# A change to a kernel

A Trainium2 kernel in Tile for eight cores. Each change is traced through the code before it is run; then its result is given, and at the end why.

## The inputs

From the reference program:

~~~python
kernel_name = 'mk_prb_d2_jaxref_r8_69645a'
~~~

The reference program's inputs, by name, type and shape, before any split over the cores:

~~~text
L0_attn_x: bfloat16 [4, 256, 512]
L0_attn_Wq: bfloat16 [512, 512]
L0_attn_Wk: bfloat16 [128, 512]
L0_attn_Wv: bfloat16 [128, 512]
L0_attn_Wo: bfloat16 [512, 512]
L0_ffn_W1: bfloat16 [512, 2048]
L0_ffn_fc1_bias: bfloat16 [2048]
L0_ffn_W2: bfloat16 [2048, 512]
L0_ffn_fc2_bias: bfloat16 [512]
L1_attn_w_qkv: bfloat16 [768, 512]
L1_attn_b_qkv: bfloat16 [768]
L1_attn_w_dense: bfloat16 [512, 512]
L1_attn_b_dense: bfloat16 [512]
L1_ffn_w12: bfloat16 [1024, 512]
L1_ffn_b12: bfloat16 [1024]
L1_ffn_w3: bfloat16 [512, 512]
L1_ffn_b3: bfloat16 [512]
~~~

## The kernel

This version passes the check below.

~~~python
import numpy as np
import ml_dtypes
import concourse.bass as bass
from concourse import mybir
BF = mybir.dt.bfloat16
F32 = mybir.dt.float32
I32 = mybir.dt.int32
ACTF = mybir.ActivationFunctionType
ALU = mybir.AluOpType
AX = mybir.AxisListType
GROUPS = [list(range(8))]
NEG = -1e30
Q2_MAX, K2_MAX = 1024.0, 81.0
Q1_MAX, K1_SUM_MAX = 16.0, 324.0
def input_shard_spec():
    all8 = ("core_a", "core_b", "hbm")
    return {
        "L0_attn_x": (("core_a", "core_b"), None, None),
        "L0_attn_Wo": (all8, None),
        "L0_ffn_W1": (None, "hbm"),
        "L0_ffn_fc1_bias": ("hbm",),
        "L0_ffn_W2": ("hbm", None),
        "L1_attn_w_qkv": (all8, None),
        "L1_attn_w_dense": (all8, None),
        "L1_ffn_w12": (all8, None),
        "L1_ffn_w3": (all8, None),
    }
def _tables():
    bf = ml_dtypes.bfloat16
    ident = np.eye(128, dtype=np.float32)
    i = np.arange(128)
    m = np.where(i[:, None] >= i[None, :], 0.0, NEG).astype(np.float32)
    consts = np.concatenate([ident, m, m.T], axis=1).astype(bf)
    inv = 1.0 / (1000000.0 ** (np.arange(0, 16, 2, dtype=np.float32) / 16))
    ang = np.outer(np.arange(256, dtype=np.float32), inv.astype(np.float32))
    emb = np.concatenate([ang, ang], axis=-1)
    sin = np.sin(emb)
    sin[:, 0:8] *= -1.0
    pen = np.where(np.arange(256) < 128, NEG, 0.0)[:, None]
    rope = np.concatenate([np.cos(emb), sin, pen, pen == 0], axis=1).astype(bf)
    return consts, rope
def kernel(tc, ins, outs):
    nc = tc.nc
    consts_np, rope_np = _tables()
    consts_d = nc.inline_tensor(consts_np, name="kconsts")
    rope_d = nc.inline_tensor(rope_np, name="krope")
    with (
        tc.sbuf_pool(name="sb", bufs=1) as sb,
        tc.sbuf_pool(name="wk", bufs=2) as wk,
        tc.psum_pool(name="big", bufs=2) as pbig,
        tc.psum_pool(name="sml", bufs=4) as psml,
        tc.manual_schedule(),
    ):
        _kernel(tc, nc, ins, outs, consts_d, rope_d, sb, wk, pbig, psml)
def _kernel(tc, nc, ins, outs, consts_d, rope_d, sb, wk, pbig, psml):
    V, A, G, PE = nc.vector, nc.scalar, nc.gpsimd, nc.tensor
    def PB(dt=F32, n=512):
        return pbig.tile([128, 2, n], dt, name="pb", tag="pb")
    def PS(dt=F32, n=512):
        return psml.tile([128, n], dt, name="ps", tag="ps")
    def PM(dt=BF, n=512):
        return PS(dt, n)
    def mm(out, lhsT, rhs, start, stop):
        return PE.matmul(out, lhsT=lhsT, rhs=rhs, start=start, stop=stop, skip_group_check=True)
    def T(name, shape, dt=BF):
        return sb.tile(shape, dt, name=name)
    A.preload_act_table_set("natural_log_exp_and_others")
    x_nat = T("x_nat", [128, 2, 512])
    consts = T("consts", [128, 128])
    wkv = T("wkv", [128, 2, 512])
    wq = T("wq", [128, 4, 512])
    x_d = ins["L0_attn_x"][:].rearrange("b t d -> (b t) d")
    nc.sync.dma_start(out=x_nat[:, 0, :], in_=x_d[0:128, :])
    nc.scalar.dma_start(out=x_nat[:, 1, :], in_=x_d[128:256, :])
    nc.sync.dma_start(out=consts[:], in_=consts_d[:, 0:128])
    nc.scalar.dma_start(out=wkv[:, 0, :], in_=ins["L0_attn_Wk"][:, :])
    nc.sync.dma_start(out=wkv[:, 1, :], in_=ins["L0_attn_Wv"][:, :])
    wo = T("wo", [64, 512])
    nc.sync.dma_start(out=wo[:], in_=ins["L0_attn_Wo"][:, :])
    w1qkv = T("w1qkv", [96, 512])
    nc.sync.dma_start(out=w1qkv[:], in_=ins["L1_attn_w_qkv"][:, :])
    nc.scalar.dma_start(out=wq[:], in_=ins["L0_attn_Wq"][:, :].rearrange("(c p) d -> p c d", p=128))
    zero = T("zero", [128, 512])
    V.memset(zero[:], 0.0)
    eps = T("eps", [128, 1], F32)
    V.memset(eps[:], 1e-5)
    ones = T("ones", [128, 128])
    V.memset(ones[:], 1.0)
    W1 = T("W1", [128, 4, 1024])
    def load_w1(c):
        nc.sync.dma_start(
            out=W1[:, :, c * 512:(c + 1) * 512],
            in_=ins["L0_ffn_W1"][:, c * 512:(c + 1) * 512].rearrange("(k p) f -> p k f", p=128))
    brow = T("brow", [8, 2, 128])
    nc.sync.dma_start(out=brow[:, 0, :], in_=ins["L0_ffn_fc1_bias"][:].rearrange("(t p) -> t p", p=128))
    load_w1(0)
    load_w1(1)
    w12 = T("w12", [128, 512])
    nc.sync.dma_start(out=w12[:], in_=ins["L1_ffn_w12"][:, :])
    w3 = T("w3", [64, 512])
    nc.sync.dma_start(out=w3[:], in_=ins["L1_ffn_w3"][:, :])
    wd = T("wd", [64, 512])
    nc.sync.dma_start(out=wd[:], in_=ins["L1_attn_w_dense"][:, :])
    W2 = T("W2", [128, 8, 512])
    nc.sync.dma_start(out=W2[:], in_=ins["L0_ffn_W2"][:, :].rearrange("(k p) f -> p k f", p=128))
    nc.sync.dma_start(out=brow[:, 1, :], in_=ins["L1_ffn_b12"][:].rearrange("(t p) -> t p", p=128))
    brs = T("brs", [128, 768])
    e0 = T("e0", [128, 128])
    V.memset(e0[:], 0.0)
    V.memset(e0[0:1, :], 1.0)
    tris = T("tris", [128, 256])
    nc.sync.dma_start(out=tris[:], in_=consts_d[:, 128:384])
    pid = nc.partition_id()
    r = pid % 2
    peer = (pid // 2) * 2 + (1 - r)
    rope = T("rope", [128, 34])
    nc.sync.dma_start(out=rope[:], in_=rope_d[bass.ds(r * 128, 128), :])
    ident = consts[:, 0:128]
    tri = tris[:, 0:128]
    triT = tris[:, 128:256]
    def warm(n):
        pw = PM(F32, 256)
        for _ in range(2 * n):
            mm(pw[:], zero[:, 0:128], zero[:, 0:256], True, True)
    warm(8)
    qn = [T(f"qn{l}", [128, 2, 544]) for l in range(2)]
    kn = [T(f"kn{l}", [128, 2, 2, 4, 32]) for l in range(2)]
    vas = [T(f"va{l}", [128, 2, 8, 48]) for l in range(2)]
    oms = [T(f"om{l}", [128, 2, 48]) for l in range(2)]
    def permute(dst, src):
        G.tensor_copy(dst[:].rearrange("p (s a g e) -> p s a g e", s=2, a=2, g=4),
                      src[:].rearrange("p (s g a e) -> p s a g e", s=2, a=2, g=4))
    wop = T("wop", [64, 512])
    wdp = T("wdp", [64, 512])
    send1 = T("send1", [128, 640])
    every1 = T("every1", [128, 8, 640])
    send2 = T("send2", [128, 1024])
    every2 = T("every2", [128, 8, 1024])
    for l in range(2):
        G.memset(kn[l][:], 0.0)
        G.memset(qn[l][:], 0.0)
        G.memset(vas[l][:], 0.0)
        G.memset(oms[l][:], 0.0)
        G.memset(oms[l][:, :, 16:32], 1.0)
        if l == 0:
            permute(wop, wo)
            G.memset(brs[:], 0.0)
    permute(wdp, wd)
    bb = T("bb", [128, 3, 512])
    for j, nm in enumerate(["L0_ffn_fc2_bias", "L1_attn_b_dense", "L1_ffn_b3"]):
        nc.sync.dma_start(out=bb[:, j, :], in_=ins[nm][:].unsqueeze(0).to_broadcast([128, 512]))
    nc.sync.dma_start(out=brs[0:1, :], in_=ins["L1_attn_b_qkv"][:].unsqueeze(0))
    def qslot(l, s):
        return qn[l][:, s, 0:512].rearrange("p (i g d) -> p i g d", i=4, g=4)
    def rsqrt_cols(var, out):
        lv = wk.tile([128, out.shape[1]], F32, name="lv")
        A.activation(lv[:], var, ACTF.Ln, bias=eps[:])
        A.activation(out, lv[:], ACTF.Exp, scale=-0.5)
    def allgather(dst, src):
        with tc.collective(replica_groups=GROUPS, shared_outs=[dst], sems=1) as cc:
            (recv,) = cc.sems
            inc = cc.remote_dma_broadcast_einops(dst, src, remote_sem=recv, repeat="R p f -> S p R f")
            cc.wait_inc(recv, inc, acquire=[dst])
    st = T("ln_st", [128, 2, 6], F32)
    mv = T("ln_mv", [128, 2, 2], F32)
    for t in range(2):
        V.bn_stats(st[:, t, :], x_nat[:, t, :])
    for t in range(2):
        V.bn_aggr(mv[:, t, :], st[:, t, :])
    rs = T("rs", [128, 2], F32)
    rsqrt_cols(mv[:, :, 1], rs[:])
    A.preload_act_table_set("gelu_apprx_tanh_and_others")
    xn = T("xn0", [128, 2, 512])
    for t in range(2):
        V.tensor_scalar(xn[:, t, :], x_nat[:, t, :], mv[:, t, 0:1], rs[:, t:t + 1], ALU.subtract, ALU.mult)
    wkvT = T("wkvT", [128, 4, 256])
    wqT = T("wqT", [128, 4, 512])
    wkv_ps = [PM(), PM()]
    for j in range(2):
        for k in range(4):
            PE.transpose(wkv_ps[j][:, k * 128:(k + 1) * 128], wkv[:, j, k * 128:(k + 1) * 128], ident)
    V.tensor_copy(wkvT[:, :, 0:128], wkv_ps[0][:].rearrange("p (k o) -> p k o", k=4))
    A.copy(wkvT[:, :, 128:256], wkv_ps[1][:].rearrange("p (k o) -> p k o", k=4))
    def prep1():
        pt = PS(BF, 640)
        for k in range(4):
            PE.transpose(pt[:, k * 160 + 64:k * 160 + 160], w1qkv[:, k * 128:(k + 1) * 128], ident[0:96, 0:96])
        for k in range(4):
            PE.transpose(pt[:, k * 160:k * 160 + 64], wop[:, k * 128:(k + 1) * 128], ident[0:64, 0:64])
        V.tensor_copy(send1[:], pt[:])
    def prep2():
        pt = PS(BF, 1024)
        for k in range(4):
            PE.transpose(pt[:, k * 128:(k + 1) * 128], w12[:, k * 128:(k + 1) * 128], ident)
        for k in range(4):
            PE.transpose(pt[:, 512 + k * 64:512 + (k + 1) * 64], w3[:, k * 128:(k + 1) * 128], ident[0:64, 0:64])
        for k in range(4):
            PE.transpose(pt[:, 768 + k * 64:768 + (k + 1) * 64], wdp[:, k * 128:(k + 1) * 128], ident[0:64, 0:64])
        V.tensor_copy(send2[:], pt[:])
    xnT = T("xnT", [128, 4, 2, 128])
    for t in range(2):
        pt = PM()
        for k in range(4):
            PE.transpose(pt[:, k * 128:(k + 1) * 128], xn[:, t, k * 128:(k + 1) * 128], ident)
        slot = r if t == 0 else 1 - r
        V.tensor_copy(xnT[:, :, bass.ds(slot, 1), :].rearrange("p k a t -> p k (a t)"),
                      pt[:].rearrange("p (k t) -> p k t", k=4))
    va0, va1 = vas
    nr = T("nr", [128, 48], F32)
    def norms(ps, j, sc):
        sq = T(f"sq{j}", [128, 16, 16], F32)
        A.activation(sq[:].rearrange("p h d -> p (h d)"), ps[:], ACTF.Square, scale=sc)
        sqs.append((sq, j))
    sqs = []
    def reduce_norms():
        sq, j = sqs.pop(0)
        V.tensor_reduce(nr[:, j * 16:(j + 1) * 16], sq[:], AX.X, ALU.add)
    def kproj0():
        pk = PM(F32, 256)
        for t in range(2):
            for k in range(4):
                mm(pk[:, t * 128:(t + 1) * 128], xnT[:, k, t, :], wkvT[:, k, 0:128], k == 0, k == 3)
        V.tensor_copy(kn[0][:, :, :, :, 0:16].rearrange("p t s g d -> p t (s g) d"),
                      pk[:].rearrange("p (t g d) -> p t g d", t=2, g=8))
        norms(pk, 2, (Q2_MAX / K2_MAX) ** 0.5)
    def vproj0():
        pv = PM(F32, 256)
        for t in range(2):
            for k in range(4):
                mm(pv[:, t * 128:(t + 1) * 128], xnT[:, k, t, :], wkvT[:, k, 128:256], k == 0, k == 3)
        V.tensor_copy(va0[:, :, :, 16:32], pv[:].rearrange("p (t g d) -> p t g d", t=2, g=8))
    def qproj0(s):
        pq = PM(F32, 256)
        for k in range(4):
            mm(pq[:], xnT[:, k, 0, :], wqT[:, k, s * 256:(s + 1) * 256], k == 0, k == 3)
        V.tensor_copy(qslot(0, s)[:, :, :, 0:16].rearrange("p i g d -> p g i d"),
                      pq[:].rearrange("p (g i d) -> p g i d", g=4, i=4))
        norms(pq, s, 1.0)
    qTt = [T(f"qT{l}", [128, 2, 4, 128]) for l in range(2)]
    def q_T(l, s, eng):
        pt = PM(BF)
        for i in range(4):
            PE.transpose(pt[:, i * 128:(i + 1) * 128], qn[l][:, s, i * 128:(i + 1) * 128], ident)
        eng(qTt[l][:, s], pt[:].rearrange("p (i t) -> p i t", i=4))
    def k_T(l, slots, dst, eng):
        pt = PM(BF, len(slots) * 256)
        for a, t in enumerate(slots):
            for s in range(2):
                c = (a * 2 + s) * 128
                PE.transpose(pt[:, c:c + 128], kn[l][:, t, s].rearrange("p g d -> p (g d)"), ident)
        eng(dst, pt[:].rearrange("p (a s t) -> p a s t", a=len(slots), s=2))
    kTs = [T(f"kT{l}", [128, 2, 2, 128]) for l in range(2)]
    kT0, kT1 = kTs
    bcf = T("bcf", [128, 8], F32)
    hT = T("hT", [128, 8, 256])
    def ffn_up(*tiles):
        for a in tiles:
            ps = PM(F32, 256)[:]
            for k in range(4):
                mm(ps, W1[:, k, a * 128:(a + 1) * 128], xnT[:, k, :, :].rearrange("p t c -> p (t c)"), k == 0, k == 3)
            A.activation(hT[:, a, :], ps, ACTF.Gelu_apprx_tanh, bias=bcf[:, a:a + 1])
    fsend = T("fsend", [128, 2])
    every_f = T("every_f", [128, 8, 2])
    safe = T("safe", [128, 1], F32)
    def check0():
        big = wk.tile([128, 1], F32, name="big")
        V.tensor_reduce(big[:], nr[:], AX.X, ALU.max)
        V.tensor_scalar(fsend[:, 0:1], big[:], Q2_MAX, None, ALU.is_gt)
    def all_safe(out, bad):
        ps = PM(F32, 8)
        mm(ps[:, 0:1], ones[:], bad, True, True)
        V.tensor_scalar(out, ps[:, 0:1], 0.5, None, ALU.is_lt)
    badk = T("badk", [128, 1])
    def check1():
        big = wk.tile([128, 1], F32, name="big1")
        V.tensor_reduce(big[:], qn[1][:].rearrange("p s (h d) -> p (s h) d", d=32)[:, :, 0:16], AX.XY, ALU.max,
                        apply_absolute_value=True)
        V.scalar_tensor_tensor(fsend[:, 1:2], big[:], Q1_MAX, badk[:], ALU.is_gt, ALU.add)
        allgather(every_f[:], fsend[:])
    def any_bad():
        ps = PM(F32, 16)
        mm(ps[0:1, 0:16], ones[:, 0:1], every_f[:].rearrange("p r c -> p (r c)"), True, True)
        tot = T("tot", [1, 1], F32)
        V.tensor_reduce(tot[:], ps[0:1, 0:16], AX.X, ALU.max)
        fl = T("fl", [1, 1], I32)
        V.tensor_scalar(fl[:], tot[:], 0.5, None, ALU.is_gt)
        return nc.values_load(fl[0:1, 0:1], min_val=0, max_val=1)
    def AV(l, n, po=None, pz=None, last=False):
        s = n // 2
        PT = PT_of(l)
        if last:
            zz, oo = PM(F32, 128)[:], PM(F32, 128)[:]
        else:
            p = PM(F32, 256)
            zz, oo = p[:, 0:128], p[:, 128:256]
        for what, out in ((1, zz), (0, oo)):
            for kt in range(2):
                for par in range(2):
                    cols = slice(16 - 16 * par, 48 - 16 * par)
                    for g in range(4):
                        w = vas[l][:, kt, s * 4 + g, cols] if what == 0 else oms[l][:, kt, cols]
                        mm(out[g * 32:g * 32 + 32, :], w, PT(n, kt, g, par), kt + par == 0, kt + par == 2)
        rz = wk.tile([128, 128], F32, name="rz")
        V.reciprocal(rz[:], zz)
        V.tensor_tensor(ctxT[l][:, n, :], oo, rz[:], ALU.mult)
    def outproj(ps, l, every, ks):
        for k in ks:
            mm(ps[:], ctxT[l][:, k, :], every(k), l == 1 and k == 0, k == 3)
    ctxT = [T(f"ctxT{l}", [128, 4, 128]) for l in range(2)]
    PT0 = [T(f"PT0_{s}", [128, 2, 4, 2, 256]) for s in range(2)]
    PT1 = T("PT1", [128, 2, 4, 2, 256])
    PTs = T("PTs", [128, 2, 4, 512])
    qTs = [[qTt[l][:, s] for s in range(2)] for l in range(2)]
    scale = [0.25, 1.0 / 16]
    def PT_of(l):
        def f(n, kt, g, par):
            if l == 1 and n < 2:
                return PTs[:, kt, g, (n * 2 + par) * 128:(n * 2 + par + 1) * 128]
            t = PT0[n // 2] if l == 0 else PT1
            return t[:, n % 2, g, kt, par * 128:(par + 1) * 128]
        return f
    def probs(l, n, gp):
        s, ip = n // 2, n % 2
        pb = PB()
        if l == 1:
            for gg in range(2):
                mm(pb[:, gg, 0:256].rearrange("p (a k) -> p a k", a=2), ident,
                   triT.unsqueeze(1).to_broadcast([128, 2, 128]), True, False)
        for kt in range(2):
            for gg in range(2):
                rows = slice(32 * (gp * 2 + gg), 32 * (gp * 2 + gg) + 32)
                mm(pb[:, gg, kt * 256:(kt + 1) * 256], kTs[l][rows, kt, s, :],
                   qTs[l][s][rows, ip * 2:ip * 2 + 2, :].rearrange("p i q -> p (i q)"), l == 0 or kt == 1, True)
        dst = PT0[s] if l == 0 else PT1
        A.activation(dst[:, ip, gp * 2:gp * 2 + 2, :, :].rearrange("p g k q -> p g (k q)"), pb[:], ACTF.Exp,
                     scale=scale[l])
    def true_max(l):
        for s in range(2):
            for g in range(4):
                rows = slice(32 * g, 32 * g + 32)
                pb = PB()
                for i in range(4):
                    for kt in range(2):
                        out = pb[:, i // 2, (i % 2) * 256 + kt * 128:(i % 2) * 256 + (kt + 1) * 128]
                        if l == 1:
                            mm(out, ident, tri if kt == 0 else rope[:, 32:33].to_broadcast([128, 128]), True, False)
                        mm(out, qTs[l][s][rows, i, :], kTs[l][rows, kt, s, :], l == 0, True)
                nm = wk.tile([128, 4], F32, name="nm")
                V.tensor_reduce(nm[:], pb[:].rearrange("p a (b k) -> p (a b) k", b=2), AX.X, ALU.max, negate=True)
                nms = wk.tile([128, 4], F32, name="nms")
                V.tensor_scalar(nms[:], nm[:], scale[l], None, ALU.mult)
                P = wk.tile([128, 4, 256], BF, name="P")
                for i in range(4):
                    A.activation(P[:, i, :], pb[:, i // 2, (i % 2) * 256:(i % 2) * 256 + 256], ACTF.Exp,
                                 bias=nms[:, i:i + 1], scale=scale[l])
                pt = PB(BF)
                for i in range(4):
                    for kt in range(2):
                        PE.transpose(pt[:, kt, i * 128:(i + 1) * 128], P[:, i, kt * 128:(kt + 1) * 128], ident)
                for kt in range(2):
                    if l == 1 and s == 0:
                        V.tensor_copy(PTs[:, kt, g, :], pt[:, kt, :])
                    else:
                        dst = PT0[s] if l == 0 else PT1
                        V.tensor_copy(dst[:, :, g, kt, :], pt[:, kt, :].rearrange("p (a c) -> p a c", a=2))
            for ip in range(2):
                AV(l, s * 2 + ip)
    ysend = T("ysend", [128, 512])
    every_y = T("every_y", [128, 8, 512])
    def ffn_down(ps, col, a0, a1, stop=True):
        for a in range(a0, a1):
            mm(ps[:], hT[:, a, col:col + 128], W2[:, a, :], a == 0, a == 7 and stop)
    xb = T("xb", [128, 512], F32)
    G.tensor_tensor(xb[:], x_nat[:, bass.ds(r, 1), :].rearrange("p a f -> p (a f)"), bb[:, 0, :], ALU.add)
    b1 = T("b1", [128, 512], F32)
    G.tensor_tensor(b1[:], bb[:, 1, :], bb[:, 2, :], ALU.add)
    for kk in range(2):
        pt = PB(BF)
        for k2 in range(2):
            for c in range(4):
                k = kk * 2 + k2
                PE.transpose(pt[:, k2, c * 128:(c + 1) * 128], wq[:, c, k * 128:(k + 1) * 128], ident)
        (A.copy if kk == 0 else V.tensor_copy)(wqT[:, kk * 2:kk * 2 + 2, :], pt[:])
    ps = PM(BF, 8)
    PE.transpose(ps[:, 0:8], brow[0:8, 0, :], ident[0:8, 0:8])
    V.tensor_copy(bcf[:], ps[:, 0:8])
    kproj0()
    ffn_up(0)
    qproj0(0)
    qproj0(1)
    reduce_norms()
    reduce_norms()
    reduce_norms()
    check0()
    ffn_up(1, 2, 3, 4)
    all_safe(safe[:], fsend[:, 0:1])
    times_safe = lambda out, in_: V.tensor_scalar(out, in_, safe[:], None, ALU.mult)
    ffn_up(5, 6)
    q_T(0, 0, times_safe)
    k_T(0, (0, 1), kT0[:], V.tensor_copy)
    ffn_up(7)
    prep1()
    allgather(every1[:], send1[:])
    A.preload_act_table_set("natural_log_exp_and_others")
    probs(0, 0, 0)
    probs(0, 0, 1)
    q_T(0, 1, times_safe)
    py = PS()
    ffn_down(py, 128, 0, 5)
    probs(0, 1, 0)
    ffn_down(py, 128, 5, 8)
    V.tensor_copy(ysend[:], py[:])
    allgather(every_y[:], ysend[:])
    probs(0, 1, 1)
    vproj0()
    AV(0, 0)
    probs(0, 2, 0)
    prep2()
    allgather(every2[:], send2[:])
    probs(0, 2, 1)
    AV(0, 1)
    probs(0, 3, 0)
    py = PS()
    ffn_down(py, 0, 0, 1)
    probs(0, 3, 1)
    AV(0, 2)
    ffn_down(py, 0, 1, 8, False)
    woT = lambda k: every1[:, :, k * 160:k * 160 + 64]
    xb2 = T("xb2", [128, 512], F32)
    G.tensor_tensor(xb2[:], xb[:], every_y[:, bass.ds(peer, 1), :].rearrange("p a f -> p (a f)"), ALU.add)
    AV(0, 3, last=True)
    outproj(py, 0, woT, (0, 1, 2, 3))
    x1 = T("x1", [128, 512], F32)
    st1 = T("ln_st1", [128, 6], F32)
    mv1 = T("ln_mv1", [128, 2], F32)
    rs1 = T("rs1", [128, 1], F32)
    xn1 = T("xn1", [128, 512])
    xn1T = T("xn1T", [128, 4, 128])
    qkv = T("qkv", [128, 2, 4, 6, 16])
    kvs = T("kvs", [128, 260])
    every_kv = T("every_kv", [128, 8, 260])
    safek = T("safek", [128, 2], F32)
    msk = T("msk", [128, 1], F32)
    G.tensor_copy(msk[:], rope[:, 33:34])
    V.tensor_scalar(oms[1][:, 1, 16:32], oms[1][:, 1, 16:32], msk[:], None, ALU.mult)
    b12 = T("b12", [128, 8])
    ps = PM(BF, 8)
    PE.transpose(ps[:, 0:8], brow[0:8, 1, :], ident[0:8, 0:8])
    V.tensor_copy(b12[:], ps[:, 0:8])
    u = T("u", [128, 512], F32)
    x4T = T("x4T", [128, 4, 128])
    x1p = T("x1p", [128, 512], F32)
    x1b = T("x1b", [128, 512], F32)
    y = T("y", [128, 512])
    ya = [T(f"ya{c}", [128, 8, 256]) for c in range(2)]
    e12 = every2[:, :, 0:512].rearrange("p s (k o) -> p s k o", k=4)
    wdT = lambda k: every2[:, :, 768 + k * 64:768 + (k + 1) * 64]
    out_v = outs[0][:].rearrange("b (h p) d -> p (b h) d", p=128)
    G.memset(kvs[:, 256:260], 0.0)
    clamp = lambda out, in_: V.tensor_scalar(out, in_, Q1_MAX, -Q1_MAX, ALU.min, ALU.max)
    def qkv_mm(out, s0, s1, c0, c1):
        bias = brs[:, s0 * 96:s1 * 96].rearrange("p (g o) -> p g o", o=96)[:, :, c0:c1]
        mm(out, e0[:], bias, True, False)
        for k in range(4):
            mm(out, xn1T[:, k, :], every1[:, s0:s1, k * 160 + 64 + c0:k * 160 + 64 + c1], False, k == 3)
    def rope_to(dst, src, shape, name):
        a, b = shape
        cos = rope[:, 0:16].unsqueeze(1).unsqueeze(1).to_broadcast([128, a, b, 16])
        t1 = wk.tile([128, a, b, 16], BF, name=name + "1")
        t2 = wk.tile([128, a, b, 16], BF, name=name + "2")
        V.tensor_tensor(t1[:], src, cos, ALU.mult)
        for hlf in range(2):
            sin = rope[:, 16 + hlf * 8:24 + hlf * 8].unsqueeze(1).unsqueeze(1).to_broadcast([128, a, b, 8])
            V.tensor_tensor(t2[:, :, :, hlf * 8:hlf * 8 + 8], src[:, :, :, 8 - hlf * 8:16 - hlf * 8], sin, ALU.mult)
        V.tensor_tensor(dst, t1[:], t2[:], ALU.add)
    def rope_q(s):
        rope_to(qslot(1, s)[:, :, :, 0:16].rearrange("p i g d -> p g i d"), qkv[:, s, :, 0:4, :], (4, 4), "rq")
    def own_mask():
        pb = PB()
        for gg in range(2):
            mm(pb[:, gg, :].rearrange("p (a k) -> p a k", a=4), ident,
               triT.unsqueeze(1).to_broadcast([128, 4, 128]), True, False)
        return pb
    def probs_by_slot(slot, gp, pb=None):
        pb = pb or PB()
        for ip in range(2):
            for gg in range(2):
                rows = slice(32 * (gp * 2 + gg), 32 * (gp * 2 + gg) + 32)
                mm(pb[:, gg, ip * 256:(ip + 1) * 256], kT1[rows, slot, 0, :],
                   qTs[1][0][rows, ip * 2:ip * 2 + 2, :].rearrange("p i q -> p (i q)"), slot == 1, True)
        A.activation(PTs[:, slot, gp * 2:gp * 2 + 2, :], pb[:], ACTF.Exp, scale=scale[1])
    def ffn1_up(half):
        pg = PS()
        mm(pg[:].rearrange("p (a t) -> p a t", a=4), ident,
           b12[:, half * 4:half * 4 + 4].unsqueeze(2).to_broadcast([128, 4, 128]), True, False)
        for a in range(4):
            for k in range(4):
                mm(pg[:, a * 128:(a + 1) * 128], e12[:, half * 4 + a, k, :], xn1T[:, k, :], False, k == 3)
        return pg
    def layer1(py, fast):
        V.tensor_tensor(x1[:], py[:], xb2[:], ALU.add)
        G.tensor_tensor(x1p[:], x1[:], b1[:], ALU.add)
        if fast:
            masked = [own_mask(), own_mask()]
            warm(3)
        V.bn_stats(st1[:], x1[:])
        V.bn_aggr(mv1[:], st1[:])
        rsqrt_cols(mv1[:, 1:2], rs1[:])
        if fast:
            A.preload_act_table_set("exp_and_others")
        V.tensor_scalar(xn1[:], x1[:], mv1[:, 0:1], rs1[:], ALU.subtract, ALU.mult)
        pt = PM()
        for k in range(4):
            PE.transpose(pt[:, k * 128:(k + 1) * 128], xn1[:, k * 128:(k + 1) * 128], ident)
        V.tensor_copy(xn1T[:], pt[:].rearrange("p (k t) -> p k t", k=4))
        pk = PM(F32, 128)[:]
        qkv_mm(pk, 0, 8, 64, 80)
        A.copy(qkv[:, :, :, 4, :], pk.rearrange("p (s g d) -> p s g d", s=2, g=4))
        ks = wk.tile([128, 1], F32, name="ks")
        junk = wk.tile([128, 128], BF, name="junk")
        def q_mm(s):
            pq = PM(F32, 256)[:]
            qkv_mm(pq, 4 * s, 4 * s + 4, 0, 64)
            A.copy(qkv[:, s, :, 0:4, :].rearrange("p g a d -> p g (a d)"), pq.rearrange("p (g f) -> p g f", g=4))
        q_mm(0)
        A.activation(junk[:], pk, ACTF.Square, accum_out=ks[:])
        pv = PM(F32, 128)
        qkv_mm(pv[:], 0, 8, 80, 96)
        A.copy(kvs[:, 128:256], pv[:])
        rope_to(kvs[:, 0:128].rearrange("p (s g d) -> p s g d", s=2, g=4), qkv[:, :, :, 4, :], (2, 4), "rk")
        V.tensor_scalar(badk[:], ks[:], K1_SUM_MAX, None, ALU.is_gt)
        rope_q(0)
        all_safe(kvs[:, 256:257], badk[:])
        allgather(every_kv[:], kvs[:])
        q_mm(1)
        V.tensor_copy(kn[1][:, 0, :, :, 0:16], kvs[:, 0:128].rearrange("p (s g d) -> p s g d", s=2, g=4))
        G.tensor_copy(va1[:, 0, :, 16:32], kvs[:, 128:256].rearrange("p (g d) -> p g d", g=8))
        cp = clamp if fast else V.tensor_copy
        def cpk(slot):
            if not fast:
                return V.tensor_copy
            return lambda out, in_: V.tensor_scalar(out, in_, safek[:, slot:slot + 1], None, ALU.mult)
        V.tensor_copy(safek[:, 0:1], kvs[:, 256:257])
        q_T(1, 0, cp)
        k_T(1, (0,), kT1[:, 0:1], cpk(0))
        pg = [ffn1_up(0)]
        A.activation(u[:], pg[0][:], ACTF.Tanh, scale=0.5)
        if fast:
            for gp in range(2):
                probs_by_slot(0, gp, masked[gp])
        rope_q(1)
        q_T(1, 1, cp)
        V.tensor_copy(kn[1][:, 1, :, :, 0:16],
                      every_kv[:, bass.ds(peer, 1), 0:128].rearrange("p c (s g d) -> p (c s) g d", s=2, g=4))
        V.tensor_copy(safek[:, 1:2], every_kv[:, bass.ds(peer, 1), 256:257].rearrange("p c f -> p (c f)"))
        G.tensor_scalar(va1[:, 1, :, 16:32],
                        every_kv[:, bass.ds(peer, 1), 128:256].rearrange("p c (g d) -> p (c g) d", g=8), msk[:], 1.0,
                        ALU.mult, ALU.mult)
        k_T(1, (1,), kT1[:, 1:2], cpk(1))
        pg.append(ffn1_up(1))
        if fast:
            for gp in range(2):
                probs_by_slot(1, gp)
            check1()
        V.scalar_tensor_tensor(u[:], u[:], 1.0, pg[0][:], ALU.add, ALU.mult)
        V.scalar_tensor_tensor(x4T[:].rearrange("p a t -> p (a t)"), u[:], 0.5, pg[1][:], ALU.mult, ALU.mult)
        if fast:
            probs(1, 2, 0)
            AV(1, 0)
            probs(1, 2, 1)
            AV(1, 1)
            probs(1, 3, 0)
        pz = PS()
        for k in range(4):
            mm(pz[:], x4T[:, k, :], every2[:, :, 512 + k * 64:512 + (k + 1) * 64], k == 0, k == 3)
        if fast:
            probs(1, 3, 1)
        V.tensor_tensor(x1b[:], pz[:], x1p[:], ALU.add)
        if fast:
            AV(1, 2)
            pz = PS()
            outproj(pz, 1, wdT, (0, 1))
            AV(1, 3, last=True)
            outproj(pz, 1, wdT, (2,))
            warm(1)
            outproj(pz, 1, wdT, (3,))
        else:
            true_max(1)
            pz = PS()
            outproj(pz, 1, wdT, range(4))
        with tc.collective(replica_groups=GROUPS, shared_outs=[ya[0][:], ya[1][:]], sems=2) as cc:
            for c in range(2):
                cs = slice(c * 256, (c + 1) * 256)
                V.tensor_tensor(y[:, cs], pz[:, cs], x1b[:, cs], ALU.add)
                inc = cc.remote_dma_broadcast_einops(ya[c][:], y[:, cs], remote_sem=cc.sems[c], repeat="R p f -> S p R f")
                cc.wait_inc(cc.sems[c], inc, acquire=[ya[c][:]])
        for c in range(2):
            (nc.sync if c == 0 else nc.scalar).dma_start(out=out_v[:, :, c * 256:(c + 1) * 256], in_=ya[c][:])
        return any_bad() if fast else None
    flag = layer1(py, True)
    with tc.If(flag != 0):
        for s in range(2):
            q_T(0, s, V.tensor_copy)
        true_max(0)
        py = PS()
        ffn_down(py, 0, 0, 8, False)
        outproj(py, 0, woT, range(4))
        layer1(py, False)
~~~

## The check

Each version is built for the chip and then run in the instruction-level simulator with its race detector on. The run must end, and the outputs must be finite and agree with the reference within bounds. A version can fail by a data race, a semaphore race, a deadlock, NaN or inf, wrong values, a read of memory that it has not written, or a refusal by the build. The simulator fills memory that was never written with NaN and refuses most reads of bytes that still belong to an earlier tile. Tile gives a tile its slot at its first write; tiles of one tag take their slots in the order in which the code first writes them, while other ready work may be reordered; a deadlock over slots is found when the kernel is built.

## Change 1, to the kernel above

~~~diff
--- before.py
+++ after.py
@@ -73,12 +73,12 @@
     nc.sync.dma_start(out=x_nat[:, 0, :], in_=x_d[0:128, :])
     nc.scalar.dma_start(out=x_nat[:, 1, :], in_=x_d[128:256, :])
     nc.sync.dma_start(out=consts[:], in_=consts_d[:, 0:128])
-    nc.scalar.dma_start(out=wkv[:, 0, :], in_=ins["L0_attn_Wk"][:, :])
-    nc.sync.dma_start(out=wkv[:, 1, :], in_=ins["L0_attn_Wv"][:, :])
     wo = T("wo", [64, 512])
     nc.sync.dma_start(out=wo[:], in_=ins["L0_attn_Wo"][:, :])
     w1qkv = T("w1qkv", [96, 512])
-    nc.sync.dma_start(out=w1qkv[:], in_=ins["L1_attn_w_qkv"][:, :])
+    nc.scalar.dma_start(out=w1qkv[:], in_=ins["L1_attn_w_qkv"][:, :])
+    nc.scalar.dma_start(out=wkv[:, 0, :], in_=ins["L0_attn_Wk"][:, :])
+    nc.sync.dma_start(out=wkv[:, 1, :], in_=ins["L0_attn_Wv"][:, :])
     nc.scalar.dma_start(out=wq[:], in_=ins["L0_attn_Wq"][:, :].rearrange("(c p) d -> p c d", p=128))
     zero = T("zero", [128, 512])
     V.memset(zero[:], 0.0)
@@ -122,7 +122,7 @@
         pw = PM(F32, 256)
         for _ in range(2 * n):
             mm(pw[:], zero[:, 0:128], zero[:, 0:256], True, True)
-    warm(8)
+    warm(5)
     qn = [T(f"qn{l}", [128, 2, 544]) for l in range(2)]
     kn = [T(f"kn{l}", [128, 2, 2, 4, 32]) for l in range(2)]
     vas = [T(f"va{l}", [128, 2, 8, 48]) for l in range(2)]
@@ -136,15 +136,16 @@
     every1 = T("every1", [128, 8, 640])
     send2 = T("send2", [128, 1024])
     every2 = T("every2", [128, 8, 1024])
-    for l in range(2):
+    permute(wop, wo)
+    def zeros(l):
         G.memset(kn[l][:], 0.0)
         G.memset(qn[l][:], 0.0)
         G.memset(vas[l][:], 0.0)
         G.memset(oms[l][:], 0.0)
         G.memset(oms[l][:, :, 16:32], 1.0)
-        if l == 0:
-            permute(wop, wo)
-            G.memset(brs[:], 0.0)
+    zeros(0)
+    G.memset(brs[:], 0.0)
+    zeros(1)
     permute(wdp, wd)
     bb = T("bb", [128, 3, 512])
     for j, nm in enumerate(["L0_ffn_fc2_bias", "L1_attn_b_dense", "L1_ffn_b3"]):
@@ -175,19 +176,18 @@
         V.tensor_scalar(xn[:, t, :], x_nat[:, t, :], mv[:, t, 0:1], rs[:, t:t + 1], ALU.subtract, ALU.mult)
     wkvT = T("wkvT", [128, 4, 256])
     wqT = T("wqT", [128, 4, 512])
+    pt = PB(BF, 640)
+    for k in range(4):
+        PE.transpose(pt[:, 0, k * 160 + 64:k * 160 + 160], w1qkv[:, k * 128:(k + 1) * 128], ident[0:96, 0:96])
+    for k in range(4):
+        PE.transpose(pt[:, 0, k * 160:k * 160 + 64], wop[:, k * 128:(k + 1) * 128], ident[0:64, 0:64])
+    V.tensor_copy(send1[:], pt[:, 0, :])
     wkv_ps = [PM(), PM()]
     for j in range(2):
         for k in range(4):
             PE.transpose(wkv_ps[j][:, k * 128:(k + 1) * 128], wkv[:, j, k * 128:(k + 1) * 128], ident)
     V.tensor_copy(wkvT[:, :, 0:128], wkv_ps[0][:].rearrange("p (k o) -> p k o", k=4))
     A.copy(wkvT[:, :, 128:256], wkv_ps[1][:].rearrange("p (k o) -> p k o", k=4))
-    def prep1():
-        pt = PS(BF, 640)
-        for k in range(4):
-            PE.transpose(pt[:, k * 160 + 64:k * 160 + 160], w1qkv[:, k * 128:(k + 1) * 128], ident[0:96, 0:96])
-        for k in range(4):
-            PE.transpose(pt[:, k * 160:k * 160 + 64], wop[:, k * 128:(k + 1) * 128], ident[0:64, 0:64])
-        V.tensor_copy(send1[:], pt[:])
     def prep2():
         pt = PS(BF, 1024)
         for k in range(4):
@@ -308,32 +308,40 @@
             mm(ps[:], ctxT[l][:, k, :], every(k), l == 1 and k == 0, k == 3)
     ctxT = [T(f"ctxT{l}", [128, 4, 128]) for l in range(2)]
     PT0 = [T(f"PT0_{s}", [128, 2, 4, 2, 256]) for s in range(2)]
-    PT1 = T("PT1", [128, 2, 4, 2, 256])
-    PTs = T("PTs", [128, 2, 4, 512])
+    PT1 = T("PT1", [128, 2, 4, 4, 256])
     qTs = [[qTt[l][:, s] for s in range(2)] for l in range(2)]
     scale = [0.25, 1.0 / 16]
     def PT_of(l):
         def f(n, kt, g, par):
-            if l == 1 and n < 2:
-                return PTs[:, kt, g, (n * 2 + par) * 128:(n * 2 + par + 1) * 128]
-            t = PT0[n // 2] if l == 0 else PT1
-            return t[:, n % 2, g, kt, par * 128:(par + 1) * 128]
+            if l == 1:
+                return PT1[:, kt, n, g, par * 128:(par + 1) * 128]
+            return PT0[n // 2][:, n % 2, g, kt, par * 128:(par + 1) * 128]
         return f
-    def probs(l, n, gp):
+    def probs0(n, gp):
         s, ip = n // 2, n % 2
         pb = PB()
-        if l == 1:
-            for gg in range(2):
-                mm(pb[:, gg, 0:256].rearrange("p (a k) -> p a k", a=2), ident,
-                   triT.unsqueeze(1).to_broadcast([128, 2, 128]), True, False)
         for kt in range(2):
             for gg in range(2):
                 rows = slice(32 * (gp * 2 + gg), 32 * (gp * 2 + gg) + 32)
-                mm(pb[:, gg, kt * 256:(kt + 1) * 256], kTs[l][rows, kt, s, :],
-                   qTs[l][s][rows, ip * 2:ip * 2 + 2, :].rearrange("p i q -> p (i q)"), l == 0 or kt == 1, True)
-        dst = PT0[s] if l == 0 else PT1
-        A.activation(dst[:, ip, gp * 2:gp * 2 + 2, :, :].rearrange("p g k q -> p g (k q)"), pb[:], ACTF.Exp,
-                     scale=scale[l])
+                mm(pb[:, gg, kt * 256:(kt + 1) * 256], kT0[rows, kt, s, :],
+                   qTs[0][s][rows, ip * 2:ip * 2 + 2, :].rearrange("p i q -> p (i q)"), True, True)
+        A.activation(PT0[s][:, ip, gp * 2:gp * 2 + 2, :, :].rearrange("p g k q -> p g (k q)"), pb[:], ACTF.Exp,
+                     scale=scale[0])
+    def own_mask():
+        pb = PB()
+        for b in range(2):
+            mm(pb[:, b, :].rearrange("p (a k) -> p a k", a=4), ident,
+               triT.unsqueeze(1).to_broadcast([128, 4, 128]), True, False)
+        return pb
+    def probs1(slot, n, pb=None):
+        s, ip = n // 2, n % 2
+        if pb is None:
+            pb = PB() if slot else own_mask()
+        for g in (0, 2, 1, 3):
+            rows = slice(32 * g, 32 * g + 32)
+            mm(pb[:, g // 2, (g % 2) * 256:(g % 2 + 1) * 256], kT1[rows, slot, s, :],
+               qTs[1][s][rows, ip * 2:ip * 2 + 2, :].rearrange("p i q -> p (i q)"), slot == 1, True)
+        A.activation(PT1[:, slot, n].rearrange("p (b g) q -> p b (g q)", b=2), pb[:], ACTF.Exp, scale=scale[1])
     def true_max(l):
         for s in range(2):
             for g in range(4):
@@ -358,11 +366,10 @@
                     for kt in range(2):
                         PE.transpose(pt[:, kt, i * 128:(i + 1) * 128], P[:, i, kt * 128:(kt + 1) * 128], ident)
                 for kt in range(2):
-                    if l == 1 and s == 0:
-                        V.tensor_copy(PTs[:, kt, g, :], pt[:, kt, :])
+                    if l == 1:
+                        V.tensor_copy(PT1[:, kt, 2 * s:2 * s + 2, g, :], pt[:, kt, :].rearrange("p (a c) -> p a c", a=2))
                     else:
-                        dst = PT0[s] if l == 0 else PT1
-                        V.tensor_copy(dst[:, :, g, kt, :], pt[:, kt, :].rearrange("p (a c) -> p a c", a=2))
+                        V.tensor_copy(PT0[s][:, :, g, kt, :], pt[:, kt, :].rearrange("p (a c) -> p a c", a=2))
             for ip in range(2):
                 AV(l, s * 2 + ip)
     ysend = T("ysend", [128, 512])
@@ -370,10 +377,6 @@
     def ffn_down(ps, col, a0, a1, stop=True):
         for a in range(a0, a1):
             mm(ps[:], hT[:, a, col:col + 128], W2[:, a, :], a == 0, a == 7 and stop)
-    xb = T("xb", [128, 512], F32)
-    G.tensor_tensor(xb[:], x_nat[:, bass.ds(r, 1), :].rearrange("p a f -> p (a f)"), bb[:, 0, :], ALU.add)
-    b1 = T("b1", [128, 512], F32)
-    G.tensor_tensor(b1[:], bb[:, 1, :], bb[:, 2, :], ALU.add)
     for kk in range(2):
         pt = PB(BF)
         for k2 in range(2):
@@ -399,37 +402,41 @@
     q_T(0, 0, times_safe)
     k_T(0, (0, 1), kT0[:], V.tensor_copy)
     ffn_up(7)
-    prep1()
     allgather(every1[:], send1[:])
+    xb = T("xb", [128, 512], F32)
+    G.tensor_tensor(xb[:], x_nat[:, bass.ds(r, 1), :].rearrange("p a f -> p (a f)"), bb[:, 0, :], ALU.add)
+    b1 = T("b1", [128, 512], F32)
+    G.tensor_tensor(b1[:], bb[:, 1, :], bb[:, 2, :], ALU.add)
     A.preload_act_table_set("natural_log_exp_and_others")
-    probs(0, 0, 0)
-    probs(0, 0, 1)
+    probs0(0, 0)
+    probs0(0, 1)
     q_T(0, 1, times_safe)
     py = PS()
     ffn_down(py, 128, 0, 5)
-    probs(0, 1, 0)
+    probs0(1, 0)
     ffn_down(py, 128, 5, 8)
     V.tensor_copy(ysend[:], py[:])
     allgather(every_y[:], ysend[:])
-    probs(0, 1, 1)
+    probs0(1, 1)
     vproj0()
     AV(0, 0)
-    probs(0, 2, 0)
+    probs0(2, 0)
     prep2()
     allgather(every2[:], send2[:])
-    probs(0, 2, 1)
+    probs0(2, 1)
     AV(0, 1)
-    probs(0, 3, 0)
+    probs0(3, 0)
     py = PS()
     ffn_down(py, 0, 0, 1)
-    probs(0, 3, 1)
+    probs0(3, 1)
     AV(0, 2)
-    ffn_down(py, 0, 1, 8, False)
+    ffn_down(py, 0, 1, 3, False)
     woT = lambda k: every1[:, :, k * 160:k * 160 + 64]
+    AV(0, 3, last=True)
+    ffn_down(py, 0, 3, 8, False)
+    outproj(py, 0, woT, (0, 1, 2, 3))
     xb2 = T("xb2", [128, 512], F32)
     G.tensor_tensor(xb2[:], xb[:], every_y[:, bass.ds(peer, 1), :].rearrange("p a f -> p (a f)"), ALU.add)
-    AV(0, 3, last=True)
-    outproj(py, 0, woT, (0, 1, 2, 3))
     x1 = T("x1", [128, 512], F32)
     st1 = T("ln_st1", [128, 6], F32)
     mv1 = T("ln_mv1", [128, 2], F32)
@@ -475,20 +482,6 @@
         V.tensor_tensor(dst, t1[:], t2[:], ALU.add)
     def rope_q(s):
         rope_to(qslot(1, s)[:, :, :, 0:16].rearrange("p i g d -> p g i d"), qkv[:, s, :, 0:4, :], (4, 4), "rq")
-    def own_mask():
-        pb = PB()
-        for gg in range(2):
-            mm(pb[:, gg, :].rearrange("p (a k) -> p a k", a=4), ident,
-               triT.unsqueeze(1).to_broadcast([128, 4, 128]), True, False)
-        return pb
-    def probs_by_slot(slot, gp, pb=None):
-        pb = pb or PB()
-        for ip in range(2):
-            for gg in range(2):
-                rows = slice(32 * (gp * 2 + gg), 32 * (gp * 2 + gg) + 32)
-                mm(pb[:, gg, ip * 256:(ip + 1) * 256], kT1[rows, slot, 0, :],
-                   qTs[1][0][rows, ip * 2:ip * 2 + 2, :].rearrange("p i q -> p (i q)"), slot == 1, True)
-        A.activation(PTs[:, slot, gp * 2:gp * 2 + 2, :], pb[:], ACTF.Exp, scale=scale[1])
     def ffn1_up(half):
         pg = PS()
         mm(pg[:].rearrange("p (a t) -> p a t", a=4), ident,
@@ -513,26 +506,26 @@
         for k in range(4):
             PE.transpose(pt[:, k * 128:(k + 1) * 128], xn1[:, k * 128:(k + 1) * 128], ident)
         V.tensor_copy(xn1T[:], pt[:].rearrange("p (k t) -> p k t", k=4))
+        def q_mm(s):
+            pq = PM(F32, 256)[:]
+            qkv_mm(pq, 4 * s, 4 * s + 4, 0, 64)
+            A.copy(qkv[:, s, :, 0:4, :].rearrange("p g a d -> p g (a d)"), pq.rearrange("p (g f) -> p g f", g=4))
         pk = PM(F32, 128)[:]
         qkv_mm(pk, 0, 8, 64, 80)
         A.copy(qkv[:, :, :, 4, :], pk.rearrange("p (s g d) -> p s g d", s=2, g=4))
         ks = wk.tile([128, 1], F32, name="ks")
         junk = wk.tile([128, 128], BF, name="junk")
-        def q_mm(s):
-            pq = PM(F32, 256)[:]
-            qkv_mm(pq, 4 * s, 4 * s + 4, 0, 64)
-            A.copy(qkv[:, s, :, 0:4, :].rearrange("p g a d -> p g (a d)"), pq.rearrange("p (g f) -> p g f", g=4))
+        A.activation(junk[:], pk, ACTF.Square, accum_out=ks[:])
         q_mm(0)
-        A.activation(junk[:], pk, ACTF.Square, accum_out=ks[:])
         pv = PM(F32, 128)
         qkv_mm(pv[:], 0, 8, 80, 96)
         A.copy(kvs[:, 128:256], pv[:])
         rope_to(kvs[:, 0:128].rearrange("p (s g d) -> p s g d", s=2, g=4), qkv[:, :, :, 4, :], (2, 4), "rk")
         V.tensor_scalar(badk[:], ks[:], K1_SUM_MAX, None, ALU.is_gt)
+        q_mm(1)
         rope_q(0)
         all_safe(kvs[:, 256:257], badk[:])
         allgather(every_kv[:], kvs[:])
-        q_mm(1)
         V.tensor_copy(kn[1][:, 0, :, :, 0:16], kvs[:, 0:128].rearrange("p (s g d) -> p s g d", s=2, g=4))
         G.tensor_copy(va1[:, 0, :, 16:32], kvs[:, 128:256].rearrange("p (g d) -> p g d", g=8))
         cp = clamp if fast else V.tensor_copy
@@ -543,13 +536,14 @@
         V.tensor_copy(safek[:, 0:1], kvs[:, 256:257])
         q_T(1, 0, cp)
         k_T(1, (0,), kT1[:, 0:1], cpk(0))
-        pg = [ffn1_up(0)]
-        A.activation(u[:], pg[0][:], ACTF.Tanh, scale=0.5)
-        if fast:
-            for gp in range(2):
-                probs_by_slot(0, gp, masked[gp])
+        if fast:
+            for n in range(2):
+                probs1(0, n, masked[n])
         rope_q(1)
         q_T(1, 1, cp)
+        pg = [ffn1_up(0)]
+        if fast:
+            probs1(0, 2)
         V.tensor_copy(kn[1][:, 1, :, :, 0:16],
                       every_kv[:, bass.ds(peer, 1), 0:128].rearrange("p c (s g d) -> p (c s) g d", s=2, g=4))
         V.tensor_copy(safek[:, 1:2], every_kv[:, bass.ds(peer, 1), 256:257].rearrange("p c f -> p (c f)"))
@@ -557,24 +551,24 @@
                         every_kv[:, bass.ds(peer, 1), 128:256].rearrange("p c (g d) -> p (c g) d", g=8), msk[:], 1.0,
                         ALU.mult, ALU.mult)
         k_T(1, (1,), kT1[:, 1:2], cpk(1))
+        if fast:
+            probs1(0, 3)
+        A.activation(u[:], pg[0][:], ACTF.Tanh, scale=0.5)
         pg.append(ffn1_up(1))
         if fast:
-            for gp in range(2):
-                probs_by_slot(1, gp)
+            probs1(1, 0)
+            probs1(1, 1)
+            AV(1, 0)
             check1()
         V.scalar_tensor_tensor(u[:], u[:], 1.0, pg[0][:], ALU.add, ALU.mult)
         V.scalar_tensor_tensor(x4T[:].rearrange("p a t -> p (a t)"), u[:], 0.5, pg[1][:], ALU.mult, ALU.mult)
         if fast:
-            probs(1, 2, 0)
-            AV(1, 0)
-            probs(1, 2, 1)
+            probs1(1, 2)
             AV(1, 1)
-            probs(1, 3, 0)
+            probs1(1, 3)
         pz = PS()
         for k in range(4):
             mm(pz[:], x4T[:, k, :], every2[:, :, 512 + k * 64:512 + (k + 1) * 64], k == 0, k == 3)
-        if fast:
-            probs(1, 3, 1)
         V.tensor_tensor(x1b[:], pz[:], x1p[:], ALU.add)
         if fast:
             AV(1, 2)
~~~

### Trace

1. The hunks, in order.
- Loads: `w1qkv` moves to the scalar queue, ahead of `wkv[:, 0, :]`. The `wkv` loads follow `wo`.
- `warm(8)` becomes `warm(5)`.
- `permute(wop, wo)` goes first on GpSimd. The memsets become `zeros(l)`, and `brs` is cleared between the two calls.
- `prep1` becomes inline code on `PB(BF, 640)`, tag `pb` instead of `ps`.
- `PTs` goes and `PT1` grows to `[128, 2, 4, 4, 256]`. `PT_of`, `probs0`, `own_mask`, `probs1` and the copy in `true_max` are rewritten.
- `xb`, `b1` and `xb2` move later. `ffn_down(py, 0, …)` is split around `AV(0, 3)`.
- `layer1`: Square before `q_mm(0)`, `q_mm(1)` before the gather of `kvs`, Tanh later. The old `probs` and `probs_by_slot` calls give way to `probs1(slot, n)`.

2. Loads and GpSimd. `permute(wop, wo)` reads `wo`, whose DMA is already in the code. `send1`, `every1`, `wop` and `wdp` are all named before use. `G.memset(brs[:], 0.0)` still precedes the DMA into `brs[0:1, :]`, so row 0 is not wiped. `oms[l][:, :, 16:32]` gets its ones after its zeros. Nothing here is read earlier than it is written.

3. The inline `send1`. The tile is 2·640·2 = 2560 B, within the 4096 B slot that `PB()` with F32 sets for the tag. Only `pt[:, 0, :]` is used, bytes 0 to 1279, which lie in one 2 KiB bank. For k = 0 the writes cover columns 64–159 and 0–63; for k = 3, 544–639 and 480–543. All 640 columns are written before `V.tensor_copy(send1[:], pt[:, 0, :])`. Each innermost run is even and starts on an even column, so the pairwise 2-byte transpose writes described by the Trainium skill's PSUM page land properly. All inputs start at partition 0, so the row tiles overlap in row group 0.

4. `pb` slots: two. The order is `send1`, the two `wqT` tiles, eight `probs0` tiles, then `masked[0]` and `masked[1]`. Between the masks and `probs1(0, n, masked[n])` the new code makes no other `PB`. `probs1(0, 2)` then takes the slot that the Exp of n = 0 frees. No cycle of slots arises.

5. `ps` slots: four. `py` is live through `AV(0, 2)` (one tile) and `AV(0, 3, last=True)` (two), four at most. In `layer1`, `pk` now ends before `pq`. `pg[0]` is live over `k_T(1, (1,))`, then with `pg[1]` and the tile of `AV(1, 0)`, three in all. At the end `pz`, `zz`, `oo` and `warm(1)` make four, as printed before. Does the split `ffn_down` break accumulation? `a == 0` starts once, parts 1–2 and 3–7 continue in the same bank, and `outproj` ends it. No other start touches that bank. This closes.

6. Indices of `PT1`. `probs1` writes `PT1[:, slot, n]` as (b g) q, with pb bank `g // 2` and column half `g % 2`, so index b·2 + g%2 equals g. `PT_of` reads `PT1[:, kt, n, g, par*128:…]`. The q columns are `ip*2` and `ip*2+1`, so par 0 and 1 match. In `true_max`, `PT1[:, kt, 2*s:2*s+2, g, :]` takes (a c) with a = ip and c = par·128 + q, which agrees. SBUF: 16 KiB replaces 8 + 8 KiB per partition. Values are in order.

7. Who writes before the reads? `probs1(0, 2)` follows `q_T(1, 1)`. `probs1(1, 0)` follows `k_T(1, (1,), …)`. `AV(1, 0)` follows both slots of n = 0, `AV(1, 1)` those of n = 1, and `AV(1, 2)` and `AV(1, 3)` come after `probs1(1, 3)`. `rope_q(1)` follows `q_mm(1)`. `xb2` is formed before `layer1`. All closed.

8. The has_written bits in `probs1`. In slot 0 the mask matmul starts each bank over all 512 columns, and the four products add with start False. In slot 1 each product starts and stops at once; g = 1 clears bits of bank 0 but not the data of g = 0. Numerically sound if the writes run one at a time.

9. Do they run one at a time? The loop is `for g in (0, 2, 1, 3)` with `rows = slice(32 * g, 32 * g + 32)` and output `pb[:, g // 2, …]`:
- g = 0: row tile 0, bank 0, columns 0–255.
- g = 2: row tile 64, bank 1, columns 0–255.
- g = 1: row tile 32, bank 0, columns 256–511.
- g = 3: row tile 96, bank 1, columns 256–511.
Each output spans all 128 partitions. So row tiles 0 and 32 both write bank 0 in every quadrant, and 64 and 96 both write bank 1.

10. Is that ordered? The Trainium skill's tensor engine page has matmuls of different row groups overlapping, with starts about 4 ns apart, while each streams 256 columns. Its PSUM page states that different row tiles may not access one bank at the same time, that software must synchronise them, and that two such writes into one bank × quadrant raise a collision. Disjoint columns do not help, since the bank is the unit. The one matmul between g = 0 and g = 1 uses another row group and bank, so it delays nothing. Two instructions on TensorE get queue order only, and no wait is put between them.

11. Did the removed code have the same shape? Old `probs` and `probs_by_slot` wrote `pb[:, gg, …]` from rows `gp * 2 + gg`: bank 0 saw only row tile 2·gp and bank 1 only 2·gp + 1 in each tile. `probs0` keeps that rule. `true_max` gives each g its own `PB`. The mask matmuls use all 128 rows, so they overlap every row tile in the array. Two distinct row tiles in one bank is therefore new with `probs1`.

12. Remaining places. `AV` writes column tiles with 128 contraction rows, so one row span. The Tanh, Square and Exp order on ScalarE reads only written PSUM. The slow path skips `probs1`, but the fast path always runs first.

13. Ranking. The only fault found is the unordered pair g = 0 / g = 1 in bank 0 (likewise 2 / 3 in bank 1), first met in `probs1(0, 0, masked[0])` and repeated in all eight calls. It is independent of input values. Slots, indices and ordering elsewhere close. The forecast is a PSUM bank conflict reported as a race; the doubt is whether the detector models row-tile concurrency, since in queue order the values would be right.

Verdict before the run: it fails with a data race (chance of passing: 27 in 100).

### Result

The version failed with a data race.

~~~text
concourse.bass_interp.WorkerRaceCondition: Worker process crashed during simulation: 1 (exit code 1), 2 (exit code 1), 3 (exit code 1), 4 (exit code 1), 5 (exit code 1), 6 (exit code 1), 7 (exit code 1), 8 (exit code 1)
Worker 1 raised bass_rust.PsumBankConflict: PSUM bank conflict (core 0): PE WRITE(pb_683) and the earlier PE WRITE(pb_683) both use PSUM bank 2, partitions 0-31, and nothing orders them: the earlier instruction is PE instruction #710 and engine PE is only synchronized with PE instructions through #708. PSUM collision: two Tensor Engine matmuls from different row tiles (stationary operands at SBUF partitions 0 and 32, tiling mode 32x128) write the same PSUM bank quadrant (partitions 0-127 and 0-127) without ordering. The PE array runs different row tiles of one tiling mode concurrently; on trn2 [cut]
Prior Instruction I-773 :  PE Matmult out=[dt.float32@pb_683_set:[[1024, 128], [1, 256]]] in=[dt.bfloat16@qT1_254_set:[[1024, 32], [1, 256]], dt.bfloat16@kT1_256_set:[[512, 32], [1, 128]]] start_tensor_calc=False stop_tensor_calc=True tile_size=(32, 128) tile_position=(0, 0) ldweights=False  layer=timed_kernel
Current Instruction I-775 :  PE Matmult out=[dt.float32@pb_683_set+256:[[1024, 128], [1, 256]]] in=[dt.bfloat16@qT1_254_set+32768:[[1024, 32], [1, 256]], dt.bfloat16@kT1_256_set+16384:[[512, 32], [1, 128]]] start_tensor_calc=False stop_tensor_calc=True tile_size=(32, 128) tile_position=(32, 0) ldweights=False  layer=timed_kernel
Prior Instruction Traceback:
File "kernel.py", line 54, in kernel
_kernel(tc, nc, ins, outs, consts_d, rope_d, sb, wk, pbig, psml)
File "kernel.py", line 594, in _kernel
flag = layer1(py, True)
File "kernel.py", line 541, in layer1
probs1(0, n, masked[n])
~~~

## Trying a fix

Steps 9 and 10 found this: I-773 and I-775 are g = 0 and g = 1 of probs1(0, n, masked[n]), from rows 0 and 32, both into bank 0 of pb_683, at columns 0 and 256. Each bank needs one row tile per tile of pb.

~~~diff
--- before.py
+++ after.py
@@ -335,12 +335,14 @@
         return pb
     def probs1(slot, n, pb=None):
-        s, ip = n // 2, n % 2
+        s, gp = n // 2, n % 2
         if pb is None:
             pb = PB() if slot else own_mask()
-        for g in (0, 2, 1, 3):
-            rows = slice(32 * g, 32 * g + 32)
-            mm(pb[:, g // 2, (g % 2) * 256:(g % 2 + 1) * 256], kT1[rows, slot, s, :],
-               qTs[1][s][rows, ip * 2:ip * 2 + 2, :].rearrange("p i q -> p (i q)"), slot == 1, True)
-        A.activation(PT1[:, slot, n].rearrange("p (b g) q -> p b (g q)", b=2), pb[:], ACTF.Exp, scale=scale[1])
+        for ip in range(2):
+            for gg in range(2):
+                rows = slice(32 * (gp * 2 + gg), 32 * (gp * 2 + gg) + 32)
+                mm(pb[:, gg, ip * 256:(ip + 1) * 256], kT1[rows, slot, s, :],
+                   qTs[1][s][rows, ip * 2:ip * 2 + 2, :].rearrange("p i q -> p (i q)"), slot == 1, True)
+        A.activation(PT1[:, slot, 2 * s:2 * s + 2, gp * 2:gp * 2 + 2, :].rearrange("p n g q -> p g n q"),
+                     pb[:].rearrange("p g (n q) -> p g n q", n=2), ACTF.Exp, scale=scale[1])
     def true_max(l):
         for s in range(2):
~~~

Bank gg now sees only row tile 2·gp + gg, and the next tile in the slot waits for the Exp. The eight calls and eight tiles stay. Calls n = 0, 1 fill s = 0 for both slots before AV(1, 0), and n = 2, 3 fill s = 1 before AV(1, 2). The layout of PT1 stays. The risks are the Exp's three free dimensions and a fault in the rest of layer1, which the crash hid. Chance of passing: 88 in 100.

The patched version passed the check.

The run confirms that one row tile per bank ends the conflict, but the patched version was not run on a chip. The patch cures the fault and leaves the printed calls alone. It gives up each call filling one whole n: `AV(1, 0)` now needs two Exps per slot, not one. "Bank gg now sees only row tile 2·gp + gg" holds for the products; in slot 0 the mask matmul, over all 128 rows, also writes the bank.

## Why change 1 failed

The Trainium skill's PSUM page gives the rule: matmuls from different row tiles may not write one PSUM bank at the same time, and software must order them. Before the change, `probs` and `probs_by_slot` indexed bank and row tile by the same `gg`.

A chip would be harmed: that page reports error 1004 for such writes into one bank and quadrant at four or more fp32 columns per matmul; here there are 256, and every output spans all four quadrants.

The trace in hindsight. Steps 9 and 10 decided it, and the message came at the first `probs1` call that step 13 predicted. The result settles step 13's doubt: the detector does model row-tile concurrency.

Step 6's layout of `PT1` holds in the patched version too, where only the split of the writes over the calls differs. Its 16 KiB is 2·4·4·256·2 = 16384 B.

Step 7's order also serves the patched version: `AV(1, 0)` comes after n = 0 and n = 1 of both slots, and `AV(1, 2)` after n = 2 and n = 3. No result shows whether the slow path was taken.

To carry over. When matmul outputs are regrouped into PSUM banks and the operands sit at 32-row offsets, list row tile against bank and 32-partition quadrant for each matmul: writes from two row tiles of one tiling mode into one bank and quadrant need an order between them, even at disjoint columns.
